# A change to a kernel

A Trainium2 kernel in raw Bass. Each change is traced through the code before it is run; then its result is given, and at the end why.

## The inputs

From the reference program:

~~~python
kernel_name = 'mk_adaln_attn_ffn_d2_seqx_r8_2a09cc'
~~~

The reference program's inputs, by name, type and shape:

~~~text
x: float32 [32, 32, 256]
itok_B_1_198: int32 [32]
itok_B_0_7: int32 [32]
cond_1: float32 [32, 1]
itok_Bx257_0_4111: int32 [32, 257]
itok_B_37_3939: int32 [32]
L0_cond_weights: float32 [200, 32, 32]
L0_attn_ln_g: float32 [256]
L0_attn_ln_b: float32 [256]
L0_attn_Wq: float32 [256, 256]
L0_attn_bq: float32 [256]
L0_attn_Wk: float32 [256, 256]
L0_attn_bk: float32 [256]
L0_attn_Wv: float32 [256, 256]
L0_attn_bv: float32 [256]
L0_attn_Wo: float32 [256, 256]
L0_attn_bo: float32 [256]
L0_cond2_Wg: float32 [256, 1024]
L0_cond2_Wu: float32 [256, 1024]
L0_cond2_Wd: float32 [1024, 256]
L0_cond2_Ag: float32 [8, 256, 16]
L0_cond2_Bg: float32 [8, 16, 1024]
L0_cond2_Au: float32 [8, 256, 16]
L0_cond2_Bu: float32 [8, 16, 1024]
L0_cond2_Ad: float32 [8, 1024, 16]
L0_cond2_Bd: float32 [8, 16, 256]
L0_ffn_w_gate: float32 [1024, 256]
L0_ffn_w_up: float32 [1024, 256]
L0_ffn_w_down: float32 [256, 1024]
L1_cond_Wq: float32 [256, 256]
L1_cond_Wk: float32 [256, 256]
L1_cond_Wv: float32 [256, 256]
L1_cond_Wo: float32 [256, 256]
L1_attn_Wq: float32 [256, 256]
L1_attn_Wk: float32 [256, 256]
L1_attn_Wv: float32 [256, 256]
L1_attn_Wo: float32 [256, 256]
L1_attn_bank_weights: float32 [16, 4]
L1_attn_memories: float32 [4, 16, 16, 16]
L1_attn_memory_norms: float32 [4, 16, 16]
L1_cond2_Wq: float32 [256, 256]
L1_cond2_Wk: float32 [128, 256]
L1_cond2_Wv: float32 [128, 256]
L1_cond2_Wo: float32 [256, 256]
L1_cond2_q_norm_scale: float32 [32]
L1_cond2_k_norm_scale: float32 [32]
L1_cond2_k_blocks: float32 [4112, 4, 16, 32]
L1_cond2_v_blocks: float32 [4112, 4, 16, 32]
L1_ffn_Wr: float32 [16, 256]
L1_ffn_bias: float32 [16]
L1_ffn_Wg: float32 [16, 256, 128]
L1_ffn_Wu: float32 [16, 256, 128]
L1_ffn_Wd: float32 [16, 128, 256]
L1_ffn_sWg: float32 [256, 128]
L1_ffn_sWu: float32 [256, 128]
L1_ffn_sWd: float32 [128, 256]
~~~

## The kernel

This version passes the check below. Parts that the changes do not touch are left out, as marked.

~~~python
import itertools
from contextlib import ExitStack
import numpy as np
import concourse.bass as bass
from concourse import mybir
F32 = mybir.dt.float32
F32R = mybir.dt.float32r
I32 = mybir.dt.int32
U32 = mybir.dt.uint32
ALU = mybir.AluOpType
ACT = mybir.ActivationFunctionType
AXX = mybir.AxisListType.X
P = 128
B, S, D = 32, 32, 256
# ... lines 15 to 22 left out
NE = 16
GRP, PHD = 4, 32
BLK, WIN, NSLOT = 16, 128, 257
NKEY = WIN + S
NU = (NKEY + BLK - 1) // BLK + 1
KVROWS = 16 * NSLOT * BLK
NGT = B + B * S // P
NWR = 3
# ... lines 31 to 36 left out
EARLY = ("ident", "ln_g", "ln_b", "adapter", "temp", "parity", "bq", "bk", "bo", "bk_parity")
NEG = -1.0e30
BIG = float(2 ** 17)
STEP = float(2 ** 100)
PI = float(np.pi)
def constants():
    p = np.arange(P)
    c = {}
    c["ident"] = np.eye(P, dtype=np.float32)
# ... lines 46 to 50 left out
    j = np.arange(NKEY)[None, :]
    t = (p % S)[:, None]
    c["band"] = np.where((j > t) & (j <= t + WIN), 0.0, NEG).astype(np.float32)
    c["jstep"] = np.broadcast_to(j.astype(np.float32) * np.float32(STEP), (P, NKEY))
# ... lines 55 to 67 left out
    c["jnum"] = np.broadcast_to(j.astype(np.float32), (P, NKEY))
# ... lines 69 to 77 left out
def chunks(w):
    k = w.shape[0] // P
# ... lines 80 to 82 left out
def layout(i):
# ... lines 84 to 108 left out
    for k in itertools.chain(EARLY, [k for k in small if k not in EARLY]):
        v = small[k]
        at[k] = (n, n + v.shape[1])
        n += v.shape[1]
# ... lines 113 to 129 left out
    ag, au, adn = [chunks(a.transpose(1, 0, 2).reshape(a.shape[1], -1)) for a in ad]
# ... lines 131 to 152 left out
    kv = [i["L1_cond2_" + n].transpose(0, 2, 1, 3).reshape(KVROWS, GRP * PHD) for n in ("k_blocks", "v_blocks")]
    f["cache"] = np.concatenate(kv, axis=1)
# ... lines 155 to 161 left out
def program(nc, small_at, x_tok_d, x_feat_d, mix_table, small_d, ints_d, wA_d, wB_d, wF_d, wG_d, wL_d, wP_d,
# ... lines 163 to 167 left out
    with ExitStack() as ctx:
        sems = {}
        def sem(name):
            if name not in sems:
                sems[name] = ctx.enter_context(nc.semaphore(name))
            return sems[name]
        def sb(name, cols, dt=F32):
            return ctx.enter_context(nc.sbuf_tensor(name, [P, cols], dt))
        small = sb("small", small_d.shape[1])
        ints = sb("ints", ints_d.shape[1], I32)
# ... lines 178 to 184 stand in the diff
        work = sb("work", 22016)
        work_at = nc.sbuf_base - 4 * work.shape[1]
        prep = sb("prep", 2048)
        prepi = sb("prepi", 640, I32)
        ps = ctx.enter_context(nc.psum_tensor("ps", [P, 8, 512], F32))
# ... lines 190 to 192 left out
        def cut(t, at, n):
            return t[:, at:at + n]
        ident = const("ident")
# ... lines 196 to 241 left out
        n_int = ints_d.shape[1] - NT - 1 - 2 * NT
        token_id = ints[:, n_int:n_int + 2 * NT]
        no_token = ints[:, n_int + 2 * NT:n_int + 2 * NT + 1]
        blank = cut(wmid, 5504, ROW)
# ... lines 246 to 262 left out
        class Attention:
            def __init__(self, inp, w_at, in_ready, load, biased, out_to):
                self.inp, self.in_ready, self.load, self.biased, self.out_to = inp, in_ready, load, biased, out_to
                w = cut(wmid, w_at, 2048).rearrange("p (m c o) -> p m c o", m=4, c=KC)
# ... lines 267 to 275 left out
            def tensor(self, pe):
# ... lines 277 to 283 left out
                def keys(q):
                    if q:
                        self.wait(pe, "k_kept", self.k_ops * q)
                    project(self.wk, q, K_BANK, "k_done")
# ... lines 288 to 300 left out
                def scores(q):
                    self.wait(pe, "k_kept", self.k_ops * (q + 1))
                    self.wait(pe, "q_kept", self.q_ops * (q + 1))
                    if q:
                        self.wait(pe, "scaled", 2 * q)
                    for g2 in range(2):
                        for c in range(KC):
                            for pr in range(4):
                                for j in range(4):
                                    t0 = (4 * (2 * q + g2) + j) * S
                                    mm = nc.tensor.matmul(
                                        ps[32 * j:32 * j + 32, pr, (2 * g2 + c) * 64:(2 * g2 + c + 1) * 64],
                                        qT[32 * pr:32 * pr + 32, c, t0:t0 + S], kpar[32 * pr:32 * pr + 32, c, :, t0:t0 + S],
                                        start=True, stop=True)
                    mm.then_inc(s("scores_done"), 1)
# ... lines 316 to 338 left out
                keys(0)
# ... lines 340 to 342 left out
                else:
                    keys(1)
                    self.first_wait(pe)
                    pe.wait_ge(sem(self.in_ready[0]), self.in_ready[1] + 4)
                scores(0)
                if self.second_input:
                    keys(1)
# ... lines 350 to 352 left out
                scores(1)
                keys(2)
                queries(2)
                value_rows(1)
                scores(2)
                weigh(0)
                keys(3)
# ... lines 360 to 364 left out
                scores(3)
# ... lines 366 to 456 left out
            def scalar(self, act):
# ... lines 458 to 480 left out
                def exponent(g):
# ... lines 482 to 484 left out
                    nc.scalar.activation(prob[g % 3], scor[:, g % 4, :], ACT.Exp).then_inc(s("exp_done"), 1)
                def place(g):
# ... lines 487 to 489 left out
                    for j in range(3):
                        q = slice(32 * j, 32 * j + 32)
                        nc.scalar.activation(pdiag[q, g % 2, :, q], scor[q, g % 4, :].rearrange("p (h k) -> p h k", h=NH),
                                             ACT.Copy).then_inc(s("placed"), 1)
                def keep_output(g):
                    self.wait(act, "pv_done", g + 1)
                    nc.scalar.activation(attT[:, :, g * P:(g + 1) * P],
                                         ps[:, O_BANK[g], 0:D].rearrange("p (c t) -> p c t", c=KC),
                                         ACT.Copy).then_inc(s("o_kept"), 1)
# ... lines 499 to 561 left out
        class Gated:
# ... lines 563 to 677 left out
            def x_split_scalar(self, act, n):
                h = slice(n * HALF, (n + 1) * HALF)
                for c in range(KC):
                    act.wait_ge(sem(self.in_ready[0]), self.in_ready[1] + 2 * n + c + 1)
                    nc.scalar.activation(self.xs[:, 0, c, h], self.source(n, c), ACT.Copy).then_inc(self.s("x_hi"), 1)
# ... lines 683 to 748 left out
            def split_down(self, act, k):
# ... lines 750 to 752 left out
                nc.scalar.activation(self.dns[:, k % 2, 0, 0:self.dn_cols], self.down[:, j, :], ACT.Copy).then_inc(s("dn_hi"), 1)
# ... lines 754 to 769 left out
            def scalar(self, act):
# ... lines 771 to 780 left out
                for i, (n, p) in enumerate(self.units):
# ... lines 782 to 791 left out
                    nc.scalar.activation(hs[:, i % 2, 0, :], hid[:, i % 3, :], ACT.Copy).then_inc(s("h_hi"), 1)
# ... lines 793 to 836 left out
        WT = 5
# ... lines 838 to 846 left out
        def prep_steps(dve):
            ts, tt, stt = nc.vector.tensor_scalar, nc.vector.tensor_tensor, nc.vector.scalar_tensor_tensor
# ... lines 849 to 889 left out
            for i in range(0, NGT, WT):
                shape = [P, WT, B * NWR]
                keys = key_row[:, i:i + WT].unsqueeze(2).to_broadcast(shape)
# ... lines 893 to 916 left out
            lim = float(np.nextafter(np.float32(np.pi), np.float32(0)))
# ... lines 918 to 928 left out
        def prep_schedule(first, later):
            counts, room, n = [], first, 0
            for k, (size, _) in enumerate(prep_steps(None)):
                if n and (room < size or k == N_SPREAD):
                    counts.append(n)
                    room, n = (first if len(counts) < UNITS else later), 0
                room, n = room - size, n + 1
            counts.append(n)
            assert sum(counts) == N_PREP and len(counts) < 2 * UNITS
# ... lines 938 to 940 left out
        assert SPREAD_UNIT < UNITS
        def prep_run(dve):
            steps = prep_steps(dve)
            done = [0]
            def run(n):
                for _ in range(n):
                    _, step = next(steps)
# ... lines 948 to 951 left out
                    step().then_inc(sem("prep_step"), 1)
                    done[0] += 1
            return run
        pairs = cut(wmid, 4096 + 1024, NH // 2 * 32).rearrange("p (i e) -> p i e", i=NH // 2)
        lin_wq = cut(wmid, 4096, 512).rearrange("p (c o) -> p c o", c=KC)
        lin_wo = cut(wmid, 4096 + 512, 512).rearrange("p (c o) -> p c o", c=KC)
        nrc = cut(wmid, 4096 + 1024 + NH // 2 * 32, KC * NBANK * NH).rearrange("p (c m) -> p c m", c=KC)
# ... lines 959 to 1069 left out
        def lin_coef(dve):
# ... lines 1071 to 1076 left out
            nc.vector.tensor_scalar(cactive, cactive, 1e-6, None, ALU.is_ge).then_inc(sem("lin_coef"), 1)
# ... lines 1078 to 1132 left out
        def lin_coef_scalar(act):
            nc.scalar.activation(rms[:, 8:12], rms[:, 8:12], ACT.Exp).then_inc(sem("lin_coef_exp"), 1)
            nc.scalar.activation(rms[:, 3:4], rms[:, 3:4], ACT.Exp).then_inc(sem("lin_coef_exp"), 1)
        def lin_first_scalar(act, c):
            act.wait_ge(sem("lin_neg"), c + 1)
            nc.scalar.activation(expo[:, c, :], neg[:, c, :], ACT.Exp).then_inc(sem("lin_exp"), 1)
        def lin_scalar(act):
            def keep_repeat(n, k):
                act.wait_ge(sem("lin_repeated"), 8 * n + k + 1)
                nc.scalar.activation(sig4[:, k, n * HALF:(n + 1) * HALF], ps[:, REP_BANK[k % 3], :], ACT.Copy)\
                    .then_inc(sem("lin_rep"), 1)
            def exponent(c):
# ... lines 1145 to 1147 left out
                nc.scalar.activation(expo[:, c, :], neg[:, c, :], ACT.Exp, scale=-1.0).then_inc(sem("lin_exp"), 1)
            def keep_memories(n):
                for c in range(KC):
                    act.wait_ge(sem("lin_mem"), 2 * n + c + 1)
                    nc.scalar.activation(comb[:, c, n * HALF:(n + 1) * HALF], ps[:, MEM_BANK[n][c], :],
                                         ACT.Copy).then_inc(sem("lin_comb"), 1)
# ... lines 1154 to 1168 left out
        kv = cut(wbig, 0, NGT * 256).rearrange("p (i f) -> p i f", i=NGT)
        raw_k = cut(wmid, 5120, 1024).rearrange("p (g k f) -> p g k f", g=NT, k=GRP)
        sqr_k = cut(wmid, 1024, 1024).rearrange("p (g k f) -> p g k f", g=NT, k=GRP)
        qtok = cut(wmid, 3072, 2048).rearrange("p (g f) -> p g f", g=NT)
        raw_q, sqr_q = (work[:, 0:8192].rearrange("p (n x) -> p n x", n=2)[:, :, i * 1024:(i + 1) * 1024]
                        .rearrange("p n (g k f) -> p n g k f", g=4, k=8) for i in range(2))
        turns_q = work[:, 0:8192].rearrange("p (n x) -> p n x", n=2)[:, :, 2048:4096] \
            .rearrange("p n (m g k f) -> p n m g k f", m=4, g=4, k=8)
        turns_k = cut(work, 6144, 1024).rearrange("p (m g k f) -> p m g k f", m=4, g=4, k=GRP)
        tables = cut(wmid, 0, 1024).rearrange("p (u m g f) -> p u m g f", u=2, m=4, g=NT)
        pT = cut(wmid, 0, 1024).rearrange("p (b a q) -> p b a q", b=4, a=2)
# ... lines 1180 to 1186 stand in the diff
        token_high = split_buf("token_rows_last", wbig_at, page_free + B // 4 * NKEY, P)
        token_r = [token_low[:, 0], token_low[:, 1], token_low[:, 2], token_high]
        assert page_free + B // 4 * NKEY + P <= wbig.shape[1]
        pst = small_buf(B * 6).rearrange("p (b x) -> p b x", b=B)
        oT = cut(wmid, 3072, 2048).rearrange("p (h t) -> p h t", h=2)
# ... lines 1192 to 1198 stand in the diff
        QT_BANK = ((0, 2), (6, 7))
        def half_of(name, n):
            u, heads, raw, sqr, turns = KIND[name]
            g = slice(4 * n, 4 * n + 4)
            ms = rms[:, 0:64] if name == "q" else rms[:, 64:96]
# ... lines 1204 to 1211 left out
        def make_tables(dve):
# ... lines 1213 to 1216 left out
            for u in (1, 0):
                for m, (w, at) in enumerate(((cosb, 0), (sinb, 16), (cosb, 16), (sinb, 0))):
                    nc.vector.tensor_tensor(tables[:, u, m], w, gsc[:, u:u + 1, at:at + 16].to_broadcast([P, NT, 16]),
# ... lines 1220 to 1224 left out
        def rotate(dve, name, n):
# ... lines 1226 to 1232 left out
            for m, f in enumerate((0, 16, 16, 0)):
                tt(turns[:, m], raw[:, :, :, f:f + 16], tab[:, m].unsqueeze(2).to_broadcast([P, 4, heads, 16]), ALU.mult)\
# ... lines 1235 to 1245 left out
            tt(o, o, ms.unsqueeze(3).to_broadcast([P, 4, heads, PHD]), ALU.mult).then_inc(sem("page_rot"), 1)
        def page_tensor(pe):
# ... lines 1248 to 1258 left out
            for c in range(KC):
                for k in range(KC):
                    tr = nc.tensor.transpose(ps[:, 4, c * D + k * P:c * D + (k + 1) * P], page_wo[:, k, c * P:(c + 1) * P], ident)
            tr.then_inc(sem("fold_turned"), 1)
# ... lines 1263 to 1275 left out
            for n in range(2):
                if n:
                    fold_shared()
                pe.wait_ge(sem("page_rot"), n + 3)
                pe.wait_ge(sem("page_v_raw"), 2)
                for hh in range(2):
                    for g in range(4 * n, 4 * n + 4):
                        tr = nc.tensor.transpose(ps[:, QT_BANK[n][hh], (g % 4) * P:(g % 4 + 1) * P],
                                                 qtok[:, g, hh * P:(hh + 1) * P], ident)
                    tr.then_inc(sem("page_qt"), 1)
            pe.wait_ge(sem("page_qm"), 8)
            pe.wait_ge(sem("page_table"), 10 + B // 4)
            pe.wait_ge(sem("page_token"), 2)
            def keys(q4):
# ... lines 1290 to 1306 stand in the diff
            def turn(b):
                pe.wait_ge(sem("page_norm"), 2 * (b + 1))
# ... lines 1309 to 1315 stand in the diff
                    pe.wait_ge(sem("page_lT"), q4)
                for a in range(2):
                    tr = nc.tensor.transpose(ps[:, 6, a * P:(a + 1) * P],
                                             plast[:, a, :, :].rearrange("p b j -> p (b j)"), ident)
                tr.then_inc(sem("page_lturned"), 1)
            def values(q4):
                pe.wait_ge(sem("page_lT"), q4 + 1)
# ... lines 1323 to 1326 left out
                for j in range(4):
                    for last in (True, False):
                        for g in range(GRP):
# ... lines 1330 to 1335 left out
                            else:
                                mm = nc.tensor.matmul(o, kv[:, 4 * q4 + j, P:2 * P][:, v], pT[:, j, g // 2, q],
                                                      start=False, stop=True)
                mm.then_inc(sem("page_pv"), 1)
            def logits(q4):
                pe.wait_ge(sem("page_o"), q4 + 1)
                for k in range(KC):
                    mm = nc.tensor.matmul(ps[:, LOGIT_BANK, D + q4 * NE:D + (q4 + 1) * NE], oT[:, k, q4 * P:(q4 + 1) * P],
                                          page_wo[:, k, D:D + NE], start=(k == 0), stop=(k == KC - 1))
                mm.then_inc(sem("route_logit"), 1)
# ... lines 1346 to 1354 stand in the diff
                    token_rows(pe, 0)
                if b == B - 2:
# ... lines 1357 to 1367 stand in the diff
                    values(b // 4 - 1)
                if b >= 4 and b % 4 == 3:
                    logits(b // 4 - 1)
            logits(B // 4 - 1)
            token_rows(pe, 2)
        def page_vector(dve):
            tt = nc.vector.tensor_tensor
            for name in ("k", "q"):
                for n in range(2):
                    rotate(dve, name, n)
            dve.wait_ge(sem("page_qt"), 3)
            for g in range(GRP):
                nc.vector.tensor_scalar(qmask[:, 16:32, g, 0, :], ps[:, QT_BANK[1][0], :].rearrange("p (b t) -> p b t", t=S),
# ... lines 1381 to 1387 stand in the diff
                nc.vector.reciprocal(pst[:, b, 4:6], pst[:, b, 2:4]).then_inc(sem("page_rec"), 1)
                dve.wait_ge(sem("page_rec"), b + 1)
# ... lines 1390 to 1396 stand in the diff
                dve.wait_ge(sem("page_turned"), b + 1)
                if b % 4 == 0 and b:
                    dve.wait_ge(sem("page_pv"), b // 4)
                nc.vector.tensor_copy(pT[:, b % 4], ps[:, 4 + b % 2, 0:2 * P].rearrange("p (a q) -> p a q", a=2))\
                    .then_inc(sem("page_pT"), 1)
            first = state["first_half"] = route_half(dve, 0)
            for b in range(B + 2):
                if b < B:
                    before(b)
                if 1 <= b <= B:
                    after(b - 1)
# ... lines 1408 to 1411 left out
        def page_scalar(act):
            def copies(name, n, bank, off):
# ... lines 1414 to 1416 left out
                nc.scalar.activation(raw.rearrange("p g k f -> p g (k f)"), got[:, :, 0:heads * PHD],
                                     ACT.Copy).then_inc(sem("page_raw"), 1)
# ... lines 1419 to 1421 left out
                if name == "k":
                    nc.scalar.activation(newkv[:, 4 * n:4 * n + 4, P:2 * P], got[:, :, P:2 * P],
                                         ACT.Copy).then_inc(sem("page_v_raw"), 1)
# ... lines 1425 to 1438 left out
            nc.scalar.activation(wo_turned.rearrange("p c k -> p (c k)"), ps[:, 4, :], ACT.Copy).then_inc(sem("fold_kept"), 1)
            act.wait_ge(sem("fold_done"), 2)
            nc.scalar.activation(page_wo[:, :, D:D + NE], ps[:, 5, 0:KC * NE].rearrange("p (k e) -> p k e", k=KC), ACT.Copy)\
                .then_inc(sem("fold_kept"), 1)
            def queries(n, hh, g):
                act.wait_ge(sem("page_qt"), 2 * n + hh + 1)
                nc.scalar.activation(qmask[:, 16 * n:16 * n + 16, g, hh, :],
                                     ps[:, QT_BANK[n][hh], :].rearrange("p (b t) -> p b t", t=S), ACT.Copy,
                                     scale=const("quad16")[:, g:g + 1]).then_inc(sem("page_qm"), 1)
            act.wait_ge(sem("page_rot"), 3)
# ... lines 1449 to 1453 left out
            def keep_last(q4):
# ... lines 1455 to 1457 left out
                nc.scalar.activation(plastT[:, q4 % 2], ps[:, 6, 0:2 * P].rearrange("p (a q) -> p a q", a=2),
                                     ACT.Copy).then_inc(sem("page_lT"), 1)
            def keep_output(q4):
                act.wait_ge(sem("page_pv"), q4 + 1)
                nc.scalar.activation(oT[:, :, q4 * P:(q4 + 1) * P].rearrange("p h (b t) -> p b h t", b=4),
                                     ps[:, 7, 0:256].rearrange("p (b h t) -> p b h t", b=4, h=2),
                                     ACT.Copy).then_inc(sem("page_o"), 1)
            def keep_keys(q4):
                kT = kTs[q4 % 2]
                act.wait_ge(sem("page_k"), q4 + 1)
                if q4 == 1:
                    act.wait_ge(sem("page_new"), 32)
                if q4 >= 2:
# ... lines 1471 to 1483 stand in the diff
            nc.scalar.activation(shared_gu, ps[:, 4, :], ACT.Copy).then_inc(sem("fold_kept"), 1)
            queries(1, 1, 0)
            queries(1, 1, 1)
            keep_keys(0)
            queries(1, 1, 2)
# ... lines 1489 to 1499 stand in the diff
                    keep_last(b // 4 - 1)
                if b == 20:
# ... lines 1502 to 1513 stand in the diff
                    keep_rows(act, 0)
            keep_last(B // 4 - 1)
            keep_output(B // 4 - 1)
        wr = wrt[:, :].rearrange("p (c e) -> p c e", c=KC)
# ... lines 1518 to 1525 left out
        def after(n, t=work, top=[r0 + 704]):
            top[0] += n
            return cut(t, top[0] - n, n)
        place = after(P).rearrange("p (g e) -> p g e", g=NT)
        own = after(P).rearrange("p (c g e) -> p c g e", c=2, g=4)
        before = after(P)
        placef = after(2 * NT).rearrange("p (c g) -> p c g", c=2)
        ebase, dbase, known, delta, second_at, second_delta = [after(NE) for _ in range(6)]
        tiles, ahead, upto = [[after(NE) for _ in range(2)] for _ in range(3)]
# ... lines 1535 to 1539 left out
        homes = [(wmid, 2048 + MOE_W * k) for k in range(5)] + [(wbig, 8000 + MOE_W * k) for k in range(2)]
# ... lines 1541 to 1547 left out
        y_tile = cut(work, 6656, 2048).rearrange("p (r f) -> p r f", r=8)
        o_at = 1024
        runs = [t.rearrange("p (r g e) -> p r g e", r=3, e=NE) for t in (cut(work, 0, 18 * NE), after(18 * NE))]
        ROUTE_BIASED, ROUTE_SHIFTED, ROUTE_UPTO = (8, 5), (14, 11), (23, 20)
        ROW_BANK = (0, 1, 4, 5)
# ... lines 1553 to 1561 stand in the diff
        jw = cut(work, o_at + 736, NOVER)
        chosen = cut(wbig, 0, 2 * T * D // P).rearrange("p (g c f) -> p g c f", g=NT, c=2)
        def token_rows(pe, g):
# ... lines 1565 to 1572 stand in the diff
            if g % 2 == 1:
                mm.then_inc(sem("rows_made"), 1)
        def count_ranks(pe, h):
            pe.wait_ge(sem(f"route_step{h}"), ROUTE_UPTO[h])
            if h == 0:
                pe.wait_ge(sem("page_kT"), 2 * (B // 4))
            first = runs[0][:, 2]
            nc.tensor.matmul(rank_of[h], before, runs[h][:, 0, 2:6], start=True, stop=False)
            nc.tensor.matmul(rank_of[h], const("ones"), runs[h][:, 2, 1:5], start=False, stop=True)
            if h == 1:
                nc.tensor.matmul(total_of[h], const("ones"), first[:, 5], start=True, stop=False)
            nc.tensor.matmul(total_of[h], const("ones"), runs[h][:, 2, 5], start=(h == 0), stop=True)\
# ... lines 1585 to 1591 left out
        def route_half(dve, h):
            tt, ts, stt = nc.vector.tensor_tensor, nc.vector.tensor_scalar, nc.vector.scalar_tensor_tensor
# ... lines 1594 to 1597 left out
            bc = lambda a: a.unsqueeze(2).to_broadcast([P, 4, NE])
            over_experts = lambda a: a.unsqueeze(1).to_broadcast([P, 4, NE])
            step = [4 * h]
            def done(ins):
                ins.then_inc(sem(f"route_step{h}"), 1)
                step[0] += 1
            def settled():
                dve.wait_ge(sem(f"route_step{h}"), step[0])
            if h == 0:
# ... lines 1607 to 1612 left out
                done(ts(ebase, e16, float(P), None, ALU.mult))
                yield
                done(ts(dbase, e16, -float(P), float(P * (NE - 1)), ALU.mult, ALU.add))
                yield
                done(tt(pairs_lt, e16.unsqueeze(1).to_broadcast([P, NE, NE]), e16.unsqueeze(2).to_broadcast([P, NE, NE]), ALU.is_lt))
                yield
                settled()
                done(ts(pairs_lt, pairs_lt, float(P), None, ALU.mult))
                yield
                yield
            if h == 0:
                dve.wait_ge(sem("route_exp"), 1)
            else:
                dve.wait_ge(sem("route_logit"), NT)
            source = logit[:, g] if h == 0 else ps[:, LOGIT_BANK, D + 64:D + P].rearrange("p (g e) -> p g e", g=4)
            done(tt(logit[:, g], source, over_experts(const("rbias")), ALU.add))
            assert step[0] == ROUTE_BIASED[h]
            yield
            settled()
# ... lines 1632 to 1635 left out
            settled()
            done(tt(prb[:, g], logit[:, g], bc(best[:, g, 0]), ALU.subtract))
            yield
            done(tt(rst[:, g, 0:2], best[:, g, 0:2], best[:, g, 0:1].to_broadcast([P, 4, 2]), ALU.subtract))
            assert step[0] == ROUTE_SHIFTED[h]
# ... lines 1641 to 1645 left out
            settled()
            done(nc.vector.tensor_copy(bidx[:, g], bidxu[:, g]))
            yield
            settled()
            done(tt(pick[:, :, g], e16.unsqueeze(1).unsqueeze(1).to_broadcast([P, 2, 4, NE]),
                    bidx[:, g, 0:2].rearrange("p g c -> p c g").unsqueeze(3).to_broadcast([P, 2, 4, NE]), ALU.is_equal))
# ... lines 1652 to 1654 left out
            settled()
            done(tt(runs[h][:, 0, 2:6], pick[:, 0, g], pick[:, 1, g], ALU.add))
            yield
            settled()
            done(tt(runs[h][:, 1, 2:6], runs[h][:, 0, 2:6], runs[h][:, 0, 1:5], ALU.add))
            yield
            settled()
            done(tt(runs[h][:, 2, 2:6], runs[h][:, 1, 2:6], runs[h][:, 1, 0:4], ALU.add))
            assert step[0] == ROUTE_UPTO[h]
            yield
            if h == 0:
                settled()
                done(nc.vector.tensor_copy(runs[1][:, :, 1], runs[0][:, 2, 5].unsqueeze(1).to_broadcast([P, 3, NE])))
            dve.wait_ge(sem("route_exp"), 2 * h + 3)
            done(reduce(rst[:, g, 2], prb[:, g], AXX, ALU.add))
            yield
            settled()
            done(stt(rst[:, g, 3], rst[:, g, 2], 1e-9, rst[:, g, 0], ALU.mult, ALU.add))
            yield
            settled()
            done(tt(rst[:, g, 3], rst[:, g, 3], rst[:, g, 1], ALU.add))
            yield
            settled()
            done(nc.vector.reciprocal(rst[:, g, 4], rst[:, g, 3]))
            yield
            if h == 0:
                yield
            if h == 1:
                settled()
                done(tt(rows_both[:, :, g, D], rst[:, g, 0:2].rearrange("p g c -> p c g"),
# ... lines 1685 to 1707 stand in the diff
                done(tt(place[:, g], place[:, g], over, ALU.add))
            yield
            settled()
            if h == 0:
                done(tt(delta, ahead[0], dbase, ALU.add))
                yield
                done(stt(upto[0], tiles[0], float(P), ahead[0], ALU.mult, ALU.add))
                yield
# ... lines 1716 to 1723 stand in the diff
                done(tt(place[:, g], place[:, g], over, ALU.add))
                yield
            else:
                done(tt(second_delta, ahead[1], known, ALU.subtract))
                settled()
                done(tt(later, later, over_experts(second_delta), ALU.mult))
                settled()
                done(tt(place[:, g], place[:, g], later, ALU.add))
            settled()
            done(tt(own, place[:, g].unsqueeze(1).to_broadcast([P, 2, 4, NE]), pick[:, :, g], ALU.mult))
            yield
            settled()
            done(reduce(placef[:, :, g], own, AXX, ALU.add))
            yield
            settled()
            nc.vector.tensor_copy(placei[:, :, g], placef[:, :, g]).then_inc(sem("route_place"), 1)
            state["route_step"] = step[0]
# ... lines 1741 to 1751 left out
        def over_vector(dve):
            tt, ts = nc.vector.tensor_tensor, nc.vector.tensor_scalar
            step = [state["route_step"]]
            def link(ins):
                ins.then_inc(sem("route_step1"), 1)
                step[0] += 1
                dve.wait_ge(sem("route_step1"), step[0])
            by_tile = lambda a: a.unsqueeze(1).to_broadcast([P, NOVER, NE])
            number = ebase[:, 0:NOVER].unsqueeze(2).to_broadcast([P, NOVER, NE])
            link(tt(tiles[1], tiles[1], tiles[0], ALU.subtract))
            link(nc.vector.scalar_tensor_tensor(ahead[1], ahead[1], upto[0][:, NE - 1:NE], ahead[0], ALU.add, ALU.subtract))
            link(nc.vector.scalar_tensor_tensor(upto[1], tiles[1], float(P), ahead[1], ALU.mult, ALU.add))
# ... lines 1764 to 1773 left out
            link(ts(jw, jw, float(P), const("slot_at"), ALU.mult, ALU.add))
# ... lines 1775 to 1780 left out
        def experts_tensor(pe):
            def turn(t):
# ... lines 1783 to 1785 left out
                for k in range(KC):
                    tr = nc.tensor.transpose(ps[:, 6 + t % 2, k * P:(k + 1) * P], tile_x(t)[:, k * P:(k + 1) * P], ident)
                tr.then_inc(sem("tile_turned"), 1)
# ... lines 1789 to 1815 left out
            for q in range(4):
                pe.wait_ge(sem("chosen_sum"), q + 1)
                for k in range(KC):
                    for g in (2 * q, 2 * q + 1):
                        tr = nc.tensor.transpose(ps[:, 2 * q + k, (g % 2) * P:(g % 2 + 1) * P], chosen[:, g, 0, k * P:(k + 1) * P],
                                                 ident)
                tr.then_inc(sem("chosen_turned"), 1)
# ... lines 1823 to 1849 left out
        def experts_scalar(act):
            for t in range(N_TILE + 1):
# ... lines 1852 to 1856 left out
                if t >= 1:
# ... lines 1858 to 1863 left out
                    nc.scalar.activation(y_tile[:, u % 8, :], ps[:, 4 + u % 2, 0:D], ACT.Copy, scale=tile_x(u)[:, D:D + 1])\
# ... lines 1865 to 1884 left out
        def route_exponents(act, h):
            g = slice(4 * h, 4 * h + 4)
            act.wait_ge(sem(f"route_step{h}"), ROUTE_SHIFTED[h])
            nc.scalar.activation(prb[:, g], prb[:, g], ACT.Exp).then_inc(sem("route_exp"), 1)
            nc.scalar.activation(rst[:, g, 0:2], rst[:, g, 0:2], ACT.Exp).then_inc(sem("route_exp"), 1)
        def keep_rows(act, b):
            act.wait_ge(sem("rows_made"), b + 1)
            for c in range(2):
                nc.scalar.activation(rows_of[c][:, 2 * b:2 * b + 2, 0:D],
                                     ps[:, ROW_BANK[b], :].rearrange("p (g f) -> p g f", g=2), ACT.Copy)\
# ... lines 1895 to 1913 left out
        wguB, wdB = weights(wF_d.shape[1], (2 * KC, HID), (HID // P, D))
# ... lines 1915 to 1924 left out
        def prep_tensor(pe, i):
# ... lines 1926 to 1928 left out
            nc.tensor.transpose(ps[:, 3, 0:B], krow[:, 0:P], ident[0:B, 0:B])
# ... lines 1930 to 1943 left out
        def cached_rows(pool, i):
# ... lines 1945 to 1947 left out
            for t in range(i * B // UNITS, (i + 1) * B // UNITS):
                gather(kv[:, t, :], cache, key_rowi[:, t:t + 1]).then_inc(sem("cached"), 16)
# ... lines 1950 to 1955 left out
        SHARED_BANK, SUM_BANK = ((7, LOGIT_BANK), (3, 2)), ((0, 1), (4, 5))
        def shared_tensor(pe):
            gu = shared_gu.rearrange("p (k m j) -> p k m j", k=KC, m=2)
            def gate_up(n):
                for m in range(2):
                    if SHARED_BANK[n][m] == LOGIT_BANK:
# ... lines 1962 to 1979 left out
        def shared_vector(dve):
            over = over_vector(dve)
            next(over)
            next(over)
# ... lines 1984 to 2003 left out
        def _(sp):
# ... lines 2005 to 2007 left out
            for pair in range(NT // 2):
                sp.wait_ge(sem(f"mix_gather{pair}"), 32)
                if pair == 1:
                    sp.dma_start(wmid[:, 0:2048], wA_d).then_inc(sem("ld_wA"), 16)
# ... lines 2012 to 2020 left out
            sp.dma_start(wbig[:, n:n + wG_d.shape[1]], wG_d).then_inc(sem("ld_wG"), 16)
            sp.dma_start(wmid[:, 2048:4096], wB_d).then_inc(sem("ld_late"), 16)
            sp.dma_start(wmid[:, 4096:4096 + wL_d.shape[1]], wL_d).then_inc(sem("ld_late"), 16)
            sp.dma_start(wrt[:, :], wR_d).then_inc(sem("ld_late"), 16)
            sp.wait_ge(sem("att_out"), ATT_TOTAL["out"])
            sp.dma_start(sorted_d.rearrange("(t p) f -> p t f", p=P),
                         blank.unsqueeze(1).to_broadcast([P, N_TILE, ROW])).then_inc(sem("sorted_blank"), 16)
# ... lines 2028 to 2030 left out
            for n in range(2):
                sp.wait_ge(sem("page_rot"), n + 1)
# ... lines 2033 to 2064 left out
        def _(pool):
# ... lines 2066 to 2085 left out
            pool.wait_ge(sem("page_rot"), 2)
            for n, t in enumerate(order):
# ... lines 2088 to 2090 left out
                gather(kv[:, t, :], new_kv, new_rowi[:, t:t + 1], T - 1).then_inc(sem(f"overlay{q4 % 4}"), 16)
# ... lines 2092 to 2095 left out
        def _(act):
            act.wait_ge(sem("masks"), 1)
            z = zeros.unsqueeze(1).to_broadcast([P, 8, 512])
            nc.scalar.activation(vpar.rearrange("p g a h d -> p g (a h d)"), z, ACT.Copy).then_inc(sem("zeroed"), 1)
# ... lines 2100 to 2172 left out
        def _(pe):
# ... lines 2174 to 2181 left out
            def mix_turn(h):
                for c in range(KC):
                    for g in range(4 * h, 4 * h + 4):
                        pe.wait_ge(sem("mix_norm"), g + 1)
                        tr = nc.tensor.transpose(ps[:, 4 + 2 * c + h, (g % 4) * P:(g % 4 + 1) * P],
                                                 xn_tok[:, g, c * P:(c + 1) * P], ident)
                    tr.then_inc(sem("mix_turned"), 1)
# ... lines 2189 to 2218 left out
~~~

## The check

Each version is built for the chip and then run in the instruction-level simulator with its race detector on. The run must end, and the outputs must be finite and agree with the reference within bounds. A version can fail by a data race, a semaphore race, a deadlock, NaN or inf, wrong values, a read of memory that it has not written, or a refusal by the build. The simulator fills memory that was never written with NaN and refuses most reads of bytes that still belong to an earlier tile.

## Change 1, to the kernel above

~~~diff
--- before.py
+++ after.py
@@ -178,7 +178,7 @@
         xT = sb("xT", KC * T)[:, :].rearrange("p (c t) -> p c t", c=KC)
         wbig = sb("wbig", wF_d.shape[1] + wG_d.shape[1])
         wbig_at = nc.sbuf_base - 4 * wbig.shape[1]
-        wmid = sb("wmid", max(wA_d.shape[1] + wB_d.shape[1] + wL_d.shape[1], 6272))
+        wmid = sb("wmid", max(wA_d.shape[1] + wB_d.shape[1] + wL_d.shape[1], 6400))
         wmid_at = nc.sbuf_base - 4 * wmid.shape[1]
         wpage = wbig[:, MOE_COLS:MOE_COLS + wP_d.shape[1]]
         wrt = sb("wrt", wR_d.shape[1])
@@ -1180,7 +1180,7 @@
         plast = cut(wmid, 1024, 256).rearrange("p (a b j) -> p a b j", a=2, b=4)
         plastT = cut(wmid, 1280, 512).rearrange("p (r a q) -> p r a q", r=2, a=2)
         vlast = cut(wmid, 1792, 1024).rearrange("p (r b f) -> p r b f", r=2, b=4)
-        pex = cut(wmid, 5120, 960).rearrange("p (r a j) -> p r a j", r=3, a=2)
+        pex = cut(wmid, 5120, 1280).rearrange("p (r a j) -> p r a j", r=4, a=2)
         page_free = MOE_COLS + wP_d.shape[1]
         masks = split_buf("masks", wbig_at, page_free, B // 4 * NKEY).rearrange("p (q j) -> p q j", q=B // 4)
         token_low = split_buf("token_rows", work_at, 10880, 3 * P).rearrange("p (j q) -> p j q", j=3)
@@ -1192,7 +1192,8 @@
         page_w = cut(wpage, 0, 1024).rearrange("p (c o) -> p c o", c=KC)
         page_wo = cut(wpage, 1024, KC * (D + NE)).rearrange("p (c o) -> p c o", c=KC)
         wo_turned = cut(wmid, 2048, 512).rearrange("p (c k) -> p c k", c=KC)
-        LOGIT_BANK = 6
+        LOGIT_BANK, NEW_AT = 6, D + P
+        SCORE_BANK = (1, 2, 3)
         gsc = small_buf(KC * PHD).rearrange("p (a f) -> p a f", a=2)
         KIND = dict(q=(0, 8, raw_q, sqr_q, turns_q), k=(1, GRP, raw_k, sqr_k, turns_k))
         KV_AT, Q_AT = 0, 4
@@ -1290,17 +1291,24 @@
                 pe.wait_ge(sem(f"overlay{q4 % 4}"), 16 * 5 * (q4 // 4 + 1))
                 if q4:
                     pe.wait_ge(sem("page_kT"), 2 * q4)
+                if q4 == 1:
+                    pe.wait_ge(sem("page_qm"), 12)
+                    pe.wait_ge(sem("page_rot"), 8)
+                if q4 >= 2:
+                    pe.wait_ge(sem("page_lT"), q4 - 1)
+                if q4 == 6:
+                    pe.wait_ge(sem("route_exp"), 1)
                 for j in range(4):
                     nc.tensor.transpose(ps[:, 0, j * P:(j + 1) * P], kv[:, 4 * q4 + j, 0:P], ident)
-                nc.tensor.transpose(ps[:, 1, 0:P], kv[:, B + q4, 0:P], ident).then_inc(sem("page_k"), 1)
+                nc.tensor.transpose(ps[:, LOGIT_BANK, NEW_AT:NEW_AT + P], kv[:, B + q4, 0:P], ident).then_inc(sem("page_k"), 1)
             def scores(b):
                 pe.wait_ge(sem("page_kT"), 2 * (b // 4) + 2)
-                if b >= 2:
-                    pe.wait_ge(sem("page_exp"), 2 * b - 2)
-                nc.tensor.matmul(ps[:, 2 + b % 2, 0:2 * NKEY].rearrange("p (a j) -> p a j", a=2), token_r[b % 4],
+                if b >= 3:
+                    pe.wait_ge(sem("page_exp"), 2 * b - 4)
+                nc.tensor.matmul(ps[:, SCORE_BANK[b % 3], 0:2 * NKEY].rearrange("p (a j) -> p a j", a=2), token_r[b % 4],
                                  masks[:, b // 4, :].unsqueeze(1).to_broadcast([P, 2, NKEY]), start=True, stop=False)
                 for a in range(2):
-                    mm = nc.tensor.matmul(ps[:, 2 + b % 2, a * NKEY:(a + 1) * NKEY],
+                    mm = nc.tensor.matmul(ps[:, SCORE_BANK[b % 3], a * NKEY:(a + 1) * NKEY],
                                           qmask[:, b, 2 * a:2 * a + 2, :, :].rearrange("p g h t -> p (g h t)"),
                                           kTs[b // 4 % 2][:, b % 4, :], start=False, stop=(a == 1))
                 mm.then_inc(sem("page_scores"), 1)
@@ -1309,7 +1317,7 @@
                 if b >= 2:
                     pe.wait_ge(sem("page_pT"), b - 1)
                 for a in range(2):
-                    tr = nc.tensor.transpose(ps[:, 4 + b % 2, a * P:(a + 1) * P], pex[:, b % 3, a, 0:P], ident)
+                    tr = nc.tensor.transpose(ps[:, 4 + b % 2, a * P:(a + 1) * P], pex[:, b % 4, a, 0:P], ident)
                 tr.then_inc(sem("page_turned"), 1)
             def turn_last(q4):
                 if q4:
@@ -1346,9 +1354,12 @@
             pe.wait_ge(sem("fold_kept"), 4)
             keys(0)
             scores(0)
+            scores(1)
             for b in range(B + 2):
-                if b + 1 < B:
-                    scores(b + 1)
+                if b % 4 == 1 and b // 4 + 1 < B // 4:
+                    keys(b // 4 + 1)
+                if b + 2 < B:
+                    scores(b + 2)
                 if b == B - 5:
                     count_ranks(pe, 0)
                 if b == B - 3:
@@ -1357,11 +1368,6 @@
                     token_rows(pe, 1)
                 if 1 <= b <= B:
                     turn(b - 1)
-                if b % 4 == 1 and b // 4 + 1 < B // 4:
-                    keys(b // 4 + 1)
-                if b == 4:
-                    pe.wait_ge(sem("page_qm"), 12)
-                    pe.wait_ge(sem("page_rot"), 8)
                 if b >= 4 and b % 4 == 0:
                     turn_last(b // 4 - 1)
                 if b >= 4 and b % 4 == 1:
@@ -1381,7 +1387,7 @@
                                         const("quad16")[:, g:g + 1], None, ALU.mult).then_inc(sem("page_rot"), 1)
             def before(b):
                 dve.wait_ge(sem("page_scores"), b + 1)
-                nc.vector.tensor_reduce(pst[:, b, 0:2], ps[:, 2 + b % 2, 0:2 * NKEY].rearrange("p (a j) -> p a j", a=2),
+                nc.vector.tensor_reduce(pst[:, b, 0:2], ps[:, SCORE_BANK[b % 3], 0:2 * NKEY].rearrange("p (a j) -> p a j", a=2),
                                         AXX, ALU.max, negate=True).then_inc(sem("page_max"), 1)
             def after(b):
                 dve.wait_ge(sem("page_exp"), 2 * b + 2)
@@ -1390,7 +1396,7 @@
                 r = pst[:, b, 4:6].unsqueeze(2)
                 if b % 4 == 0 and b:
                     dve.wait_ge(sem("page_lturned"), b // 4)
-                x = pex[:, b % 3]
+                x = pex[:, b % 4]
                 tt(plast[:, :, b % 4, :], x[:, :, P:NKEY], r.to_broadcast([P, 2, S]), ALU.mult).then_inc(sem("page_norm"), 1)
                 tt(x[:, :, 0:P], x[:, :, 0:P], r.to_broadcast([P, 2, P]), ALU.mult).then_inc(sem("page_norm"), 1)
             def keep(b):
@@ -1471,13 +1477,13 @@
                     act.wait_ge(sem("page_scores"), 4 * q4 - 4)
                 nc.scalar.activation(kT[:, :, 0:P], ps[:, 0, :].rearrange("p (b j) -> p b j", b=4), ACT.Copy)\
                     .then_inc(sem("page_kT"), 1)
-                nc.scalar.activation(kT[:, :, P:NKEY], ps[:, 1, 0:P].rearrange("p (b j) -> p b j", b=4), ACT.Copy)\
+                nc.scalar.activation(kT[:, :, P:NKEY], ps[:, LOGIT_BANK, NEW_AT:NEW_AT + P].rearrange("p (b j) -> p b j", b=4), ACT.Copy)\
                     .then_inc(sem("page_kT"), 1)
-            def last_values(q4):
+            def last_values(q4, part):
                 act.wait_ge(sem(f"overlay{q4 % 4}"), 16 * 5 * (q4 // 4 + 1))
                 if q4 >= 2:
                     act.wait_ge(sem("page_pv"), q4 - 1)
-                for j in range(4):
+                for j in part:
                     nc.scalar.activation(vlast[:, q4 % 2, j], kv[:, B + q4, P:2 * P], ACT.Copy, scale=const("quad")[:, j:j + 1])\
                         .then_inc(sem("page_vlast"), 1)
             act.wait_ge(sem("fold_done"), 3)
@@ -1489,11 +1495,11 @@
             queries(1, 1, 3)
             for b in range(B):
                 act.wait_ge(sem("page_max"), b + 1)
-                if b >= 3:
-                    act.wait_ge(sem("page_turned"), b - 2)
-                    act.wait_ge(sem("page_norm"), 2 * b - 4)
+                if b >= 4:
+                    act.wait_ge(sem("page_turned"), b - 3)
+                    act.wait_ge(sem("page_norm"), 2 * b - 6)
                 for a in range(2):
-                    nc.scalar.activation(pex[:, b % 3, a, :], ps[:, 2 + b % 2, a * NKEY:(a + 1) * NKEY], ACT.Exp,
+                    nc.scalar.activation(pex[:, b % 4, a, :], ps[:, SCORE_BANK[b % 3], a * NKEY:(a + 1) * NKEY], ACT.Exp,
                                          bias=pst[:, b, a:a + 1], accum_out=pst[:, b, 2 + a:3 + a])\
                         .then_inc(sem("page_exp"), 1)
                 if b % 4 == 0 and b:
@@ -1502,12 +1508,12 @@
                     act.wait_ge(sem("route_logit"), 4)
                     nc.scalar.activation(logit[:, 0:4], ps[:, LOGIT_BANK, D:D + 64].rearrange("p (g e) -> p g e", g=4), ACT.Copy)\
                         .then_inc(sem("route_exp"), 1)
-                if b % 4 == 2 and b // 4 + 1 < B // 4:
+                if b % 4 == 1 and b // 4 + 1 < B // 4:
                     keep_keys(b // 4 + 1)
                 if b % 4 == 2 and b > 2:
                     keep_output(b // 4 - 1)
-                if b % 4 == 3:
-                    last_values(b // 4)
+                if b % 4 != 1:
+                    last_values(b // 4, {0: (0,), 2: (1,), 3: (2, 3)}[b % 4])
                 if b == 25:
                     route_exponents(act, 0)
                 if b == B - 1:
@@ -1553,9 +1559,10 @@
         pairs_lt = after(NE * NE).rearrange("p (a b) -> p a b", a=NE)
         behind = cut(work, 288, NE * NE).rearrange("p (a b) -> p a b", a=NE)
         steps7 = cut(work, 288, NE * 7).rearrange("p (e k) -> p e k", e=NE)
-        rank_of = [ps[:, 1 + h, P:P + 64].rearrange("p (g e) -> p g e", g=4) for h in range(2)]
-        total_of = [ps[:, 1 + h, P + 64:P + 64 + NE] for h in range(2)]
-        RANKS_READ = 37
+        ranked = [ps[:, 2 * h, P:P + 64 + NE] for h in range(2)]
+        rank_kept = after(64 + NE)
+        rank_of, total_of = [[x[:, 0:64].rearrange("p (g e) -> p g e", g=4) for x in ranked], [x[:, 64:64 + NE] for x in ranked]]
+        RANKS_READ = 29
         over_t = cut(work, o_at, NOVER * NE).rearrange("p (j e) -> p j e", j=NOVER)
         over_oh = cut(work, o_at + 256, NOVER * NE).rearrange("p (j e) -> p j e", j=NOVER)
         over_b = cut(work, o_at + 496, NOVER * NE).rearrange("p (j e) -> p j e", j=NOVER)
@@ -1565,8 +1572,9 @@
             b = ROW_BANK[g // 2]
             if g == 0:
                 pe.wait_ge(sem("page_kT"), 2 * (B // 4))
+                pe.wait_ge(sem("route_step0"), RANKS_READ)
             if g == 2:
-                pe.wait_ge(sem("route_step0"), RANKS_READ)
+                pe.wait_ge(sem("page_exp"), 2 * B)
             for k in range(KC):
                 mm = nc.tensor.matmul(ps[:, b, (g % 2) * D:(g % 2 + 1) * D], oT[:, k, g * P:(g + 1) * P], page_wo[:, k, 0:D],
                                       start=(k == 0), stop=(k == KC - 1))
@@ -1685,23 +1693,31 @@
                         rst[:, g, 4].unsqueeze(1).to_broadcast([P, 2, 4]), ALU.mult))
             dve.wait_ge(sem("route_rank"), h + 1)
             over, later = own[:, 0], own[:, 1]
-            done(stt(steps7, total_of[h].unsqueeze(2).to_broadcast([P, NE, 7]), 1.0 / P,
+            rank, total = rank_of[h], total_of[h]
+            if h == 0:
+                done(nc.vector.tensor_copy(rank_kept, ranked[0]))
+                assert step[0] == RANKS_READ
+                rank = rank_kept[:, 0:64].rearrange("p (g e) -> p g e", g=4)
+                total = rank_kept[:, 64:64 + NE]
+                yield
+                settled()
+            done(stt(steps7, total.unsqueeze(2).to_broadcast([P, NE, 7]), 1.0 / P,
                      e16[:, 1:8].unsqueeze(1).to_broadcast([P, NE, 7]), ALU.mult, ALU.is_gt))
             yield
             if h == 1:
-                done(tt(place[:, g], rank_of[h], over_experts(ebase), ALU.add))
+                done(tt(place[:, g], rank, over_experts(ebase), ALU.add))
             settled()
             done(reduce(tiles[h], steps7, AXX, ALU.add))
             if h == 0:
-                done(tt(place[:, g], rank_of[h], over_experts(ebase), ALU.add))
+                done(tt(place[:, g], rank, over_experts(ebase), ALU.add))
                 yield
             else:
-                done(stt(over, rank_of[h], float(P), over_experts(delta), ALU.is_ge, ALU.mult))
+                done(stt(over, rank, float(P), over_experts(delta), ALU.is_ge, ALU.mult))
             settled()
             done(tt(behind, pairs_lt, tiles[h].unsqueeze(1).to_broadcast([P, NE, NE]), ALU.mult))
             yield
             if h == 1:
-                done(tt(later, rank_of[1], over_experts(second_at), ALU.is_ge))
+                done(tt(later, rank, over_experts(second_at), ALU.is_ge))
             settled()
             done(reduce(ahead[h], behind, AXX, ALU.add))
             if h == 1:
@@ -1716,8 +1732,7 @@
                 done(ts(second_at, tiles[0], float(P), float(P), ALU.mult, ALU.add))
                 yield
                 settled()
-                done(stt(over, rank_of[h], float(P), over_experts(delta), ALU.is_ge, ALU.mult))
-                assert step[0] == RANKS_READ
+                done(stt(over, rank, float(P), over_experts(delta), ALU.is_ge, ALU.mult))
                 yield
                 done(stt(known, upto[0], upto[0][:, NE - 1:NE], ahead[0], ALU.subtract, ALU.add))
                 settled()
~~~

### Trace

1. The diff in order.
 - `wmid` minimum goes from 6272 to 6400 columns.
 - `pex` goes from 3 to 4 slots, wmid 5120..6400.
 - `NEW_AT = D + P` = 384 and `SCORE_BANK = (1, 2, 3)` are new.
 - `keys` puts its fifth transpose in bank 6, columns 384..511, instead of bank 1, and gains waits for q4 = 1, q4 >= 2 and q4 = 6.
 - `scores`, `before` and the Exp loop rotate over banks 1, 2, 3.
 - `turn` and `after` use `b % 4`.
 - The PE loop runs scores two ahead and issues `keys` earlier; the waits at b = 4 go.
 - `keep_keys` reads bank 6 and moves to b % 4 == 1; `last_values` is split into parts.
 - Ranks move to banks 0 and 2, with an SBUF copy `rank_kept`; `RANKS_READ` becomes 29 and its wait moves to g = 0. A `page_exp` wait is added at g = 2.

2. `pex`. Slots of 320 columns end at 5120 + 4*320 = 6400, which is the new minimum, so the slice is in bounds. Reuse: Exp(b) for b >= 4 waits `page_turned` b-3 and `page_norm` 2b-6. At b = 4 that is turn(0) done and both normalisations of b = 0 done. At b = 31 it is 28 and 56, which covers b = 27, the previous owner of slot 3. The added 6080..6399 overlays `raw_k` up to 6144, consumed in `rotate`. Other owners of 6144..6399 would be in omitted lines. Growth is 512 bytes, and the total cannot be formed.

3. Score banks. scores(b) for b >= 3 waits `page_exp` 2b-4. At b = 3 that is 2, so Exp(0) has read bank 1. At b = 31 it is 58, so Exp(28) has read bank 2 (28 % 3 = 1). The DVE max of the same bank precedes Exp through `page_max`. The first uses of banks 1, 2, 3 are scores(0), (1), (2). Bank 2 held `QT_BANK[0][1]`, whose ACT reads count into `page_qm`; PE waits 8 of those first. This rotation closes.

4. Does the new place in bank 6 meet another user at the first trip? `QT_BANK = ((0, 2), (6, 7))`, so for n = 1, hh = 0 the query transposes fill bank 6, columns 0..511: four blocks of 128. The block for g = 7 is exactly columns 384..511. Its reader is DVE: after `dve.wait_ge(sem("page_qt"), 3)`, four `tensor_scalar` calls read `ps[:, QT_BANK[1][0], :]` whole, each adding one to `page_rot`. Rotations account for 1..4, since PE itself waits `page_rot` n + 3 = 4 before the n = 1 transposes; the four reads therefore bring 5..8.

5. What does PE wait for between those transposes and the fifth transpose of keys(0)? The printed waits are `page_qm` 8, `page_table` 10 + 8, `page_token` 2, `fold_kept` 4 and `overlay0` 80. `page_qm` 8 comes from ACT's first-half queries, banks 0 and 2; `page_qm` 12 would add bank 7, still not bank 6. In the printed lines `fold_kept` is raised by ACT copies of turned or folded weights, gated where the wait is printed by `fold_done`. The overlays are pool gathers, started after `page_rot` 2. In `page_vector`, nothing follows the four reads until `before(0)`, which waits `page_scores` 1, and PE raises that only after keys(0). Thus no DVE instruction there can report the reads' end except `page_rot` itself.

6. Where is `page_rot` 8 awaited? In the new code inside `keys`, under `if q4 == 1:`. With q4 = 0 that branch is skipped, and `if q4:` is skipped too. Before the change keys(0) wrote its fifth block in bank 1, and the first bank 6 write was `turn_last(0)` at b = 4, after the b = 4 waits. The moved wait precedes that write and scores(16), but not the keys(0) write. PE can therefore overwrite columns 384..511 while, or before, DVE reads them for batches 28..31. The Trainium skill's PSUM page says that two engines in the same bank and quadrant at once raise a collision, and that PSUM is to be semaphore-guarded by bank and quadrant. The omitted `page_table` and `page_token` producers are not visible; nothing printed makes them follow the DVE reads.

7. Later bank 6 traffic. keys(2) at b = 5 waits `page_lT` 1, so ACT has read turn_last(0). keys(6) at b = 21 waits `route_exp` 1, after ACT's logit read at b = 20. keys(7) waits `page_lT` 6. ACT's reads of the new keys end before scores(4q) through `page_kT`, ahead of turn_last. These close, leaving only the first trip.

8. ACT order. keep_keys(1) at b = 1 waits `page_k` 2; PE issues keys(1) at its b = 1, after scores(2), which needs no exponent. Its `page_qm` 12 and `page_rot` 8 come before either engine's loop. keep_keys(2) at b = 5 waits `page_scores` 4. No cycle. The `last_values` parts (0), (1), (2, 3) still make four increments per group.

9. Ranks. For h = 0 the count at `ROUTE_UPTO` is 23; the runs copy, reduce, stt, add and reciprocal give 28, and the copy gives 29, matching the assert. `rank_kept` is written by that copy, and `settled()` precedes its reads. count_ranks(0) into bank 0 follows `page_kT` 16. token_rows(0) at b = 29 then waits 29. Whether the DVE generator reaches that step before a wait on turn(28) depends on its pacing in omitted lines 1408 to 1411, so a hang there is only possible. For h = 1, bank 2's last scores are b = 31, covered by `page_exp` 64 at g = 2; the call site of count_ranks(1) is omitted.

10. Forecast: the fault met first is the unordered pair on bank 6, columns 384..511: the keys(0) transpose on PE against the four DVE query reads, with `page_rot` 8 awaited only from keys(1). It precedes the loop and any pacing trouble at b = 29. A race report is expected.

Verdict before the run: it fails with a data race (chance of passing: 10 in 100).

### Result

The version failed with a data race.

~~~text
PsumBankConflict: PSUM bank conflict (core 0): DVE READ(ps) and the earlier PE WRITE(ps) both use PSUM bank 6, partitions 0-31, and nothing orders them: the earlier instruction is PE instruction #1812 and engine DVE is only synchronized with PE instructions through #1803.
Prior Instruction I-5962 :  PE Matmult out=[dt.float32@ps_set+3456:[[4096, 128], [1, 128]]] in=[dt.float32@small_set:[[2868, 128], [1, 128]], dt.float32@wbig_set+8192:[[16128, 128], [1, 128]]] start_tensor_calc=True stop_tensor_calc=True is_transpose=True tile_size=(128, 128) tile_position=(0, 0)  update:S[page_k]++1
Current Instruction I-3020 : DVE TensorScalarPtr wait:S[page_qt]>=3 out=[dt.float32@work_set+4096:[[22016, 128], [256, 16], [1, 32]]] in=[dt.float32@ps_set+3072:[[4096, 128], [1, 512]], dt.float32@small_set+1150:[[2868, 128], [1, 1]]] op0=AluOpType.mult reverse0=False op1=AluOpType.bypass reverse1=False apply_transpose=False is_tensor_scalar_addr=False is_scalar_tensor_tensor=False is_tensor_tensor_scan=False negate_second_output=False  update:S[page_rot]++1
~~~

## Trying a fix

Step 6 found it. The earlier instruction #1812, updating `page_k`, is the fifth transpose of `keys(0)`; the DVE read of bank 6 is a `qmask` multiply raising `page_rot`. A repair must await `page_rot` 8 in `keys(0)`; `q4 == 1` comes too late.

~~~diff
--- before.py
+++ after.py
@@ -1292,7 +1292,8 @@
                 if q4:
                     pe.wait_ge(sem("page_kT"), 2 * q4)
+                if q4 == 0:
+                    pe.wait_ge(sem("page_rot"), 8)
                 if q4 == 1:
                     pe.wait_ge(sem("page_qm"), 12)
-                    pe.wait_ge(sem("page_rot"), 8)
                 if q4 >= 2:
                     pe.wait_ge(sem("page_lT"), q4 - 1)
~~~

The four DVE reads need only `page_qt` 3, raised before `keys(0)`, so the earlier wait cannot close a cycle; it also still covers scores(16). Counts and space stay unchanged. The remaining risk is a fault hidden behind the first: the left-out pacing of `route_half` against the wait for 29 at `token_rows(0)`, or another owner of the wider `pex`. Both rest on left-out lines; a pass is likely. Chance of passing: 80 in 100.

The patched version passed the check.

The run confirms that no race or hang remains in the simulator, and that `token_rows(0)` and the wider `pex` pass there; the patched version was not run on a chip. The patch cures the fault, with the three score banks, the four `pex` slots and the earlier `keys` calls kept. The wait also stands ahead of the four bank 0 transposes of keys(0), which do not touch bank 6. The try said that a repair must wait in `keys(0)`, which is too strict: any PE wait for `page_rot` 8 ahead of the fifth transpose orders the two.

## Why change 1 failed

The deciding rule is the PSUM page of the Trainium skill: engines that share a bank and quadrant need a semaphore between them, whatever columns they touch. Before the change the fifth transpose of keys(0) wrote bank 1, and the `page_rot` 8 wait at b = 4 preceded `turn_last(0)`, the first write to bank 6 in the loop.

By that page, overlap on a chip raises a collision and mostly gives wrong reads. A write that lands early would replace bank 6 columns 384..511 before DVE reads them. Neither was run on a chip.

The trace in hindsight. The forecast was right, and by the real cause; steps 4 to 6 decided it, and they hold. Recounted: four reads bring `page_rot` to 5..8; scores(31) waits `page_exp` 58; `RANKS_READ` is 23 + 5 + 1 = 29.

The patched version keeps the `RANKS_READ` wait at token_rows(0) and the `pex` layout, so the possible hang of step 9 and the doubt about wmid columns 6144..6399 in step 2 did not fail there in the simulator. Steps 2, 6 and 9 leaned in part on left-out lines and said so.

To carry over. When a write moves to another PSUM bank, or a wait moves under a loop-index condition, check the first trip separately: list the last accesses of other engines to that bank and quadrant, and find a wait, or a chain of waits through other engines, that orders the first write after them.
